# A change to a kernel

A Trainium2 kernel in Tile. Each change is traced through the code before it is run; then its result is given, and at the end why.

## The inputs

From the reference program:

~~~python
kernel_name = 'mk_sandwich_d1_jaxref_r4_343e3b'
_drawn_inputs = setup_inputs
def setup_inputs(seed: int=0):
    np.random.seed(seed)
    _w = jnp.asarray
    def _L0_attn_setup():
        import jax, jax.numpy as jnp
        import numpy as np
        H = 16
        G = 4
        THETA = 10000.0
        def _rope(x, cos, sin):
            x0 = x[..., ::2]
            x1 = x[..., 1::2]
            r0 = x0 * cos - x1 * sin
            r1 = x0 * sin + x1 * cos
            return jnp.stack([r0, r1], axis=-1).reshape(x.shape)
        key = jax.random.key(seed)
        ks = jax.random.split(key, 5)
        B, S, D = (2, 512, 256)
        return {'x': jax.random.normal(ks[0], (B, S, D), jnp.float32), 'Wq': jax.random.normal(ks[1], (D, D), jnp.float32) * 0.02, 'Wk': jax.random.normal(ks[2], (D, D // G), jnp.float32) * 0.02, 'Wv': jax.random.normal(ks[3], (D, D // G), jnp.float32) * 0.02, 'Wo': jax.random.normal(ks[4], (D, D), jnp.float32) * 0.02}
    _L0_attn_in = _L0_attn_setup()
    def _L0_ffn_setup():
        import jax, jax.numpy as jnp
        import numpy as np
        THRESH_FACTOR = 0.7
        def ternary_quantize(w):
            delta = THRESH_FACTOR * jnp.mean(jnp.abs(w))
            return jnp.where(w > delta, 1.0, jnp.where(w < -delta, -1.0, 0.0)).astype(w.dtype)
        key = jax.random.key(seed)
        k1, k2, k3 = jax.random.split(key, 3)
        B, S, D_IN, D_OUT = (8, 1024, 256, 256)
        inp = {'input': jax.random.normal(k1, (B, S, D_IN), dtype=jnp.float32), 'weight': jax.random.normal(k2, (D_OUT, D_IN), dtype=jnp.float32) * (1.0 / np.sqrt(D_IN)), 'alpha': jnp.ones((1,), dtype=jnp.float32), 'bias': jax.random.normal(k3, (D_OUT,), dtype=jnp.float32) * (1.0 / np.sqrt(D_IN))}
        return inp
    _L0_ffn_in = _L0_ffn_setup()
    _d = {'L0_attn_x': _L0_attn_in['x'], 'L0_attn_Wq': _L0_attn_in['Wq'], 'L0_attn_Wk': _L0_attn_in['Wk'], 'L0_attn_Wv': _L0_attn_in['Wv'], 'L0_attn_Wo': _L0_attn_in['Wo'], 'L0_ffn_weight': _L0_ffn_in['weight'], 'L0_ffn_alpha': _L0_ffn_in['alpha'], 'L0_ffn_bias': _L0_ffn_in['bias']}
    _x0 = _d['L0_attn_x']
    _d['L0_attn_x'] = jax.random.normal(jax.random.fold_in(jax.random.key(seed), 1), (8, 1024, 256), dtype=_x0.dtype)
    del _x0
    return _d
def setup_inputs(seed=0):
    import zlib
    import numpy as np
    out = dict(_drawn_inputs(seed))
    spreads = {}
    factors = {'L0_attn_Wq': 3.738, 'L0_attn_Wk': 3.697, 'L0_ffn_bias': 8.0}
    for name, (base, spread) in spreads.items():
        noise = np.random.default_rng([zlib.crc32(name.encode()), seed]).standard_normal(out[name].shape)
        drawn = base * np.exp(spread * noise) if base else spread * noise
        out[name] = jnp.asarray(drawn.astype(out[name].dtype))
    for name, factor in factors.items():
        out[name] = (out[name] * factor).astype(out[name].dtype)
    return out
~~~

## The kernel

This version passes the check below. Parts that the changes do not touch are left out, as marked.

~~~python
from contextlib import ExitStack
import concourse.bass as bass
import concourse.tile as tile
from concourse import mybir
from concourse.masks import make_identity
from concourse._compat import with_exitstack
F32 = mybir.dt.float32
F32R = mybir.dt.float32r
AF = mybir.ActivationFunctionType
ALU = mybir.AluOpType
AX = mybir.AxisListType
PSUM = bass.MemoryType.PSUM
DRAM = bass.MemoryType.DRAM
P = 128
H = 16
HKV = 4
G = H // HKV
HD = 16
UT = 4
UQ = UT * P
# ... lines 21 to 23 left out
def kernel_body(
    ctx: ExitStack,
    tc: tile.TileContext,
    x: bass.AP,
    w_q: bass.AP,
    w_k: bass.AP,
    w_v: bass.AP,
    w_o: bass.AP,
# ... lines 32 to 39 stand in the diff
    B, S, D = x.shape
    DK = HKV * HD
    ROT = D + DK
    QKV = ROT + DK
    ND = D // P
    NK = S // P
    UPB = S // UQ
    NU = B * UPB
    NROW = 3 * HD
# ... lines 49 to 51 left out
    const = ctx.enter_context(tc.tile_pool(name="const", bufs=1))
    xp = ctx.enter_context(tc.tile_pool(name="xp", bufs=2))
    small = ctx.enter_context(tc.tile_pool(name="small", bufs=4))
    work = ctx.enter_context(tc.tile_pool(name="work", bufs=2))
    qkp = ctx.enter_context(tc.tile_pool(name="qkp", bufs=1))
    ep = ctx.enter_context(tc.tile_pool(name="ep", bufs=4))
    avp = ctx.enter_context(tc.tile_pool(name="avp", bufs=5))
    tailp = ctx.enter_context(tc.tile_pool(name="tailp", bufs=1))
    dram = ctx.enter_context(tc.tile_pool(name="dram", bufs=3, space=DRAM))
    ps_mx = ctx.enter_context(tc.tile_pool(name="ps_mx", bufs=2, space=PSUM))
    ps_e = ctx.enter_context(tc.tile_pool(name="ps_e", bufs=3, space=PSUM))
    ps_av = ctx.enter_context(tc.tile_pool(name="ps_av", bufs=1, space=PSUM))
    def load_x(u, tag, bufs):
        b, half = divmod(u, UPB)
        t = xp.tile([P, UT, D], F32, tag=tag, name=f"{tag}_{u}", bufs=bufs)
        src = x[b, half * UQ : (half + 1) * UQ, :].rearrange("(t p) d -> p t d", p=P)
        for ts in (slice(0, 2), slice(2, 4)) if u == 0 else (slice(0, 4),):
# ... lines 69 to 71 left out
    ident = const.tile([P, P], F32, name="ident")
# ... lines 73 to 75 left out
    fill = const.tile([32, 2, P], F32, name="fill")
    for i, value in enumerate((0.0, -1.0)):
        nc.gpsimd.memset(fill[:, i, :], value)
    ident_r = const.tile([P, P], F32R, name="ident_r")
    nc.scalar.copy(ident_r, ident)
    wqkv = tailp.tile([P, ND, QKV], F32, tag="hl0", name="wqkv")
    for src, lo, n in ((w_q, 0, D), (w_k, D, DK), (w_v, ROT, DK)):
# ... lines 83 to 95 stand in the diff
    bias_bc = const.tile([P, D], F32, name="bias_bc")
    nc.sync.dma_start(out=bias_bc, in_=bias.partition_broadcast(P))
    alpha_bc = const.tile([P, 1], F32, name="alpha_bc")
    nc.sync.dma_start(out=alpha_bc, in_=alpha.partition_broadcast(P))
    k_st, v_aug, q_st = [], [], []
    for i in range(2):
        q_st.append(const.tile([P, G, 2, UQ], F32R, name=f"q_st{i}"))
    for i in range(3):
        k_st.append(const.tile([P, 2, S], F32R, name=f"k_st{i}"))
        v_aug.append(const.tile([P, NK, HKV, 32], F32, name=f"v_aug{i}"))
    def fill_rows(st, value, lo, n):
        width = st.shape[1] * st.shape[2] * (st.shape[3] if len(st.shape) > 3 else 1)
        for a in range(2):
            dst = st[64 * a + lo : 64 * a + lo + n].bitcast(F32)
            nc.sync.dma_start(
                out=dst.rearrange("p j c t -> p (j c t)" if len(st.shape) > 3 else "p c t -> p (c t)"),
                in_=fill_d[value : value + 1, 0:width].to_broadcast([n, width]),
            )
    def fill_constant_parts(i):
# ... lines 115 to 122 stand in the diff
        else:
            nc.scalar.copy(hi, src)
    def split_lo(eng, lo, src, hi):
        eng.tensor_tensor(lo, src, hi.bitcast(F32), ALU.subtract)
# ... lines 127 to 138 stand in the diff
            spare[0] += 1
            if spare[0] % 5 < 2:
                return ps_mx.tile(shape, dtype, tag="sm", name=name)
        return ps_e.tile(shape, dtype, tag="se", name=name)
    wt = const.tile([P, ND, D], F32R, name="wt")
    ffn = {}
    def measure():
        ffn["ones"] = work.tile([P, P], F32, tag="qt", name="ones")
        nc.gpsimd.memset(ffn["ones"], 1.0)
        ffn["w"] = tailp.tile([P, ND, D], F32, tag="a0", name="fw")
        nc.sync.dma_start(out=ffn["w"], in_=ffn_w.rearrange("(c p) d -> p c d", p=P))
    def add_up():
        part = ffn["part"] = small.tile([P, 1], F32, tag="part", name="part")
# ... lines 152 to 167 left out
        pt = psum([P, ND, D], "pt_w")
# ... lines 169 to 182 left out
        sc = small.tile([P, 2, 2], F32, tag="lnsc", name="lnsc")[:, :, :n]
# ... lines 184 to 187 left out
    def ln_apply(eng, dst, src, stats):
        mv, sc = stats
        for t in range(src.shape[1]):
# ... lines 191 to 194 left out
            eng.tensor_scalar(
                dst[:, t, :],
                src[:, t, :],
                sc[:, 0, t : t + 1] if eng is nc.gpsimd else mv[:, t, 0:1],
                sc[:, 1, t : t + 1],
                ALU.add if eng is nc.gpsimd else ALU.subtract,
# ... lines 201 to 226 stand in the diff
                self.xn = [xn[:, 2 * p : 2 * p + 2, :] for p in range(2)]
                self.xs = [xs[:, :, 2 * p : 2 * p + 2, :] for p in range(2)]
            else:
                self.xn = [
                    tailp.tile([P, 2, D], F32, tag=f"xn{p}", name=f"xn_{u}_{p}") for p in range(2)
                ]
                self.xs = [
                    ep.tile([P, 2, 2, D], F32R, tag="e", name=f"xs_{u}_{p}") for p in range(2)
                ]
        def stats(self, p):
            self.sc[p] = ln_stats(x_sb[self.u][:, 2 * p : 2 * p + 2, :])
        def norm(self, p, eng=None):
            src = x_sb[self.u][:, 2 * p : 2 * p + 2, :]
            ln_apply(eng or self.eng, self.xn[p], src, self.sc[p])
        def hi(self, p, eng=None):
            split_hi(eng or self.eng, self.xs[p][:, 0], self.xn[p])
        def lo(self, p):
            split_lo(self.eng, self.xs[p][:, 1], self.xn[p], self.xs[p][:, 0])
        def begin(self, p):
            self.stats(p)
            self.norm(p)
            self.hi(p)
# ... lines 249 to 337 stand in the diff
            for a in range(2):
                for band, l in enumerate((0, 0, 1)):
                    row = 64 * a + HD * band
                    nc.sync.dma_start(
# ... lines 342 to 366 stand in the diff
        nc.vector.tensor_scalar(shift, shift, -1.0, None, ALU.mult)
        return sel, selk, shift
# ... lines 369 to 385 stand in the diff
        def q(self, j, p):
# ... lines 387 to 399 stand in the diff
    def stack_queries(u):
        for a in range(2):
            for band, l in enumerate((0, 1, 0)):
# ... lines 403 to 412 stand in the diff
        if u < NU - 1:
            return q_st[u % 2][:, j, r2, :]
        return q_st[u % 2][:, :, r2, j * P : (j + 1) * P]
    def max_half(k, r2):
        i, m = divmod(k, NK)
        u = i // G
        ch, t = divmod(m, UT)
        queries = block_queries(i, r2)
        queries = queries[:, t * P : (t + 1) * P] if u < NU - 1 else queries[:, t]
# ... lines 422 to 424 left out
        sc = ps_mx.tile([P, 2, 512], F32, tag="sm", name=f"sm_{i}_{m}_{r2}")
# ... lines 426 to 441 left out
        hl = mhl[i] = small.tile([P, 2, 2, 2 * UT], F32R, tag="mhl", name=f"mhl_{i}")
        order = "(r t)" if i // G < NU - 1 else "(t r)"
        hi, lo = (hl[:, :, l].rearrange(f"p a {order} -> p t a r", r=2) for l in range(2))
        nc.vector.tensor_copy(hi, mc)
        nc.vector.tensor_tensor(lo, mc, hi.bitcast(F32), ALU.subtract)
    def shift_rows(i):
        hl = mhl.pop(i)
        pm = psum([8 * UT, P], f"pm_{i}", F32R)
        nc.tensor.transpose(pm, hl.rearrange("p a l x -> p (a l x)"), ident_r)
        mh = work.tile([8 * UT, P], F32, tag="mh", name=f"mh_{i}")
        nc.scalar.copy(mh, pm.bitcast(F32))
        n = 4 * UT
        for a in range(2):
            row = 64 * a + NROW
            dst = block_queries(i)[row : row + 2].bitcast(F32)
# ... lines 457 to 463 stand in the diff
        queries = block_queries(i, r2)
        e = es[n, r2] = ep.tile([P, 2, 512], F32, tag="e", name=f"e_{i}_{kt}_{r2}")
        late = n + LEAD >= NSTEP
        if late:
            sc2 = ps_mx.tile([P, 2, 512], F32, tag="sm", name=f"se_{i}_{kt}_{r2}")
        for a in range(2):
            rows = slice(64 * a, 64 * a + 64)
            if late:
                sc = sc2[:, a, :]
# ... lines 473 to 486 left out
    def av_step(n):
# ... lines 488 to 493 left out
        for r in (1, 2, 3, 0):
            nc.tensor.matmul(
# ... lines 496 to 499 left out
                stop=(kt == NK - 1),
            )
        if kt == NK - 1:
            a = av_sb[u, j] = avp.tile([P, UQ], F32, tag="avsb", name=f"avsb_{i}")
            if n < NSTEP - 1:
                nc.scalar.copy(a, av_ps[0])
            else:
# ... lines 507 to 512 stand in the diff
            self.u = u
            self.xr = load_x(u, "xr", 1)
            self.a, self.on, self.hl, self.xt, self.x1, self.sc = {}, {}, {}, {}, {}, {}
        def new(self, what, p):
            shape, dtype = ([P, 2, 2, D], F32R) if what == "hl" else ([P, 2, D], F32)
            return tailp.tile(shape, dtype, tag=f"{what}{p}", name=f"{what}_{self.u}_{p}")
        def eng(self, p):
# ... lines 520 to 555 stand in the diff
                split_hi(nc.gpsimd, hl[:, 0], self.on[p])
# ... lines 557 to 569 stand in the diff
            x1 = self.x1[p] = self.new("x1", p)
            ln_apply(self.eng(p), x1, self.a[p], self.sc[p])
            self.eng(p).tensor_tensor(x1, x1, self.xr[:, self.tiles(p), :], ALU.add)
        def norm(self, p):
            self.on[p] = self.new("xn", p)
            ln_apply(self.eng(p), self.on[p], self.x1[p], self.sc[p])
        def stats_a(self, p):
            self.sc[p] = ln_stats(self.a[p])
            self.add(p)
        def stats_x(self, p):
            self.sc[p] = ln_stats(self.x1[p])
            self.norm(p)
            self.split(p)
        def stats_f(self, p):
            self.sc[p] = ln_stats(self.a[p])
            self.end(p)
        def ffn(self, p):
# ... lines 587 to 595 stand in the diff
                nc.scalar.activation(f, pf, AF.Identity, scale=alpha_bc)
                eng.tensor_tensor(f, f, bias, ALU.add)
            else:
                eng.scalar_tensor_tensor(f, pf, alpha_bc, bias, ALU.mult, ALU.add)
        def end(self, p):
            u, f = self.u, self.a[p]
            ln_apply(self.eng(p), f, f, self.sc[p])
            self.eng(p).tensor_tensor(f, self.x1[p], f, ALU.add)
            b, half = divmod(u, UPB)
            tiles = out[b, half * UQ : (half + 1) * UQ, :].rearrange("(t p) d -> p t d", p=P)
            nc.sync.dma_start(out=tiles[:, self.tiles(p), :], in_=f)
    class LastTail(Tail):
        width = 1
        def __init__(self, u):
            super().__init__(u)
            self.xn = qkp.tile([P, UT, D], F32, tag="xn", name="xn_last", bufs=2)
        def new(self, what, p):
            i = (B - 3) % 3 if what == "x1" else (B - 2) % 3
            if what == "xn":
                return self.xn[:, p : p + 1]
            if what == "hl":
                tile = k_st[i][:, p // 2, (p % 2) * 2 * D : (p % 2 + 1) * 2 * D]
                return tile.rearrange("p (l t d) -> p l t d", l=2, t=1)
            return v_aug[i][:, 2 * p : 2 * p + 2].rearrange("p t r d -> p (t r d)").unsqueeze(1)
        def eng(self, p):
# ... lines 621 to 632 stand in the diff
        sf = sa
        def sx(self, p):
            self.sc[p] = ln_stats(self.x1[p])
        def warm(self, n):
            for _ in range(n):
                nc.tensor.matmul(self.junk, ident_r, k_st[1][:, 0, :UQ], start=True, stop=True)
    todo = {}
    def at(step, f, *args):
        assert step >= -START
        todo.setdefault(step, []).append((f, args))
    projects, tails = {}, {}
    def begin_project(u):
        projects[u] = Project(u, nc.gpsimd)
    def begin_tail(u):
        tails[u] = Tail(u) if u < NU - 1 else LastTail(u)
    def part(of, u, name, *args):
        getattr(of[u], name)(*args)
# ... lines 650 to 665 stand in the diff
        (21, "n", 1), (22, "x", 0), (23, "o", 1), (23, "ffn", 0), (24, "attn", 1),
        (25, "stats_a", 1), (25, "stats_f", 0), (26, "n", 2), (27, "stats_x", 1), (28, "o", 2),
        (29, "attn", 2), (29, "x", 1), (30, "stats_a", 2), (30, "ffn", 1), (31, "stats_f", 1),
# ... lines 669 to 684 stand in the diff
        return lambda: getattr(projects[0], name)(*args)
    def second(name, *args):
        return lambda: getattr(projects[1], name)(*args)
# ... lines 688 to 719 stand in the diff
    for u in range(3, NU):
        start = SPU * (u - 3)
# ... lines 722 to 730 stand in the diff
    for u in range(2, NU):
        at(SPU * (u - 1) + 1, stack_queries, u)
    for u in range(NU - 1):
        start = SPU * (u + 1)
        at(start + 1, begin_tail, u)
        for k, *p in T_PARTS:
            at(start + k, part, tails, u, *p)
# ... lines 738 to 743 left out
        first, end = halves_by(n - 1), halves_by(n)
# ... lines 745 to 769 left out
    due, picks = [], []
    with tc.manual_schedule(engines={E.PE, E.DVE, E.Activation, E.Pool}):
        sels = row_pickers()
        warm.append(ps_av.tile([P, UQ], F32, tag="av", name="warm"))
        keep_warm(11)
        p0 = projects[0] = Project(0, nc.vector)
# ... lines 776 to 789 stand in the diff
        load(2)
# ... lines 791 to 820 stand in the diff
            step(n)
    with tc.manual_schedule(engines={E.PE, E.DVE}):
        for n in range(2, NSTEP + 1):
            step(n)
        assert not todo and not due
    spare[0] = 1
    with tc.manual_schedule(engines={E.PE, E.DVE, E.Activation, E.Pool}):
        last = tails[NU - 1]
        last.junk = ps_av.tile([P, UQ], F32, tag="av", name="junk")
        for name, p in (
# ... lines 831 to 833 left out
            ("stats_f", 3),
        ):
            getattr(last, name)(p)
def _tables(S, D, DK):
    import numpy as np
    inv = np.float32(1.0) / np.float32(10000.0) ** (
# ... lines 840 to 852 stand in the diff
    "L0_attn_Wk",
    "L0_attn_Wv",
    "L0_attn_Wo",
    "L0_ffn_weight",
    "L0_ffn_alpha",
    "L0_ffn_bias",
]
def kernel(**inputs):
    import numpy as np
    import concourse.bacc as bacc
    from concourse.bass_utils import run_bass_kernel_spmd
# ... lines 864 to 871 stand in the diff
        args.append(
            nc.dram_tensor(
                f"in_{name}", a.shape, mybir.dt.from_np(a.dtype), kind="ExternalInput"
            ).ap()
        )
    args.append(nc.dram_tensor("out_x", shape, F32, kind="ExternalOutput").ap())
# ... lines 878 to 881 left out
~~~

## The check

Each version is built for the chip and then run in the instruction-level simulator with its race detector on. The run must end, and the outputs must be finite and agree with the reference within bounds. A version can fail by a data race, a semaphore race, a deadlock, NaN or inf, wrong values, a read of memory that it has not written, or a refusal by the build. The simulator fills memory that was never written with NaN and refuses most reads of bytes that still belong to an earlier tile. Tile gives a tile its slot at its first write; tiles of one tag take their slots in the order in which the code first writes them, while other ready work may be reordered; a deadlock over slots is found when the kernel is built.

## Change 1, to the kernel above

~~~diff
--- before.py
+++ after.py
@@ -32,8 +32,10 @@
     ffn_w: bass.AP,
     alpha: bass.AP,
     bias: bass.AP,
-    cos: bass.AP,
-    sin: bass.AP,
+    cos_q: bass.AP,
+    sin_q: bass.AP,
+    cos_k: bass.AP,
+    sin_k: bass.AP,
     out: bass.AP,
 ):
     nc = tc.nc
@@ -83,13 +85,16 @@
         nc.sync.dma_start(
             out=wqkv[:, :, lo : lo + n], in_=src.rearrange("(c p) n -> p c n", p=P)
         )
-    cos_sb = const.tile([P, NK, ROT // 2], F32, name="cos_sb")
-    sin_sb = const.tile([P, NK, ROT], F32, name="sin_sb")
+    cos_q_sb, sin_q_sb = (const.tile([P, S], F32, name=f"{n}_q_sb") for n in ("cos", "sin"))
+    cos_k_sb = const.tile([P, NK, DK // 2], F32, name="cos_k_sb")
+    sin_k_sb = const.tile([P, NK, DK], F32, name="sin_k_sb")
+    nc.sync.dma_start(out=cos_k_sb, in_=cos_k)
+    nc.sync.dma_start(out=sin_k_sb, in_=sin_k)
     fill_d = dram.tile([2, 32 * P], F32, tag="fill", name="fill_d", bufs=1)
     for half in range(UPB):
-        ts = slice(half * UT, (half + 1) * UT)
-        nc.sync.dma_start(out=cos_sb[:, ts, :], in_=cos[:, ts, :])
-        nc.sync.dma_start(out=sin_sb[:, ts, :], in_=sin[:, ts, :])
+        tok = slice(half * UQ, (half + 1) * UQ)
+        nc.sync.dma_start(out=cos_q_sb[:, tok], in_=cos_q[:, tok])
+        nc.sync.dma_start(out=sin_q_sb[:, tok], in_=sin_q[:, tok])
         if half == 0:
             nc.sync.dma_start(out=fill_d.rearrange("i (p c) -> p i c", p=32), in_=fill)
             x_sb[1] = load_x(1, "x", 2)
@@ -115,8 +120,6 @@
         if i > 0:
             fill_rows(k_st[i], 1, NROW, 64 - NROW)
         nc.gpsimd.memset(v_aug[i], 1.0)
-        if i == 1:
-            fill_rows(q_st[i], 0, NROW, 64 - NROW)
     def split_hi(eng, hi, src):
         if eng is nc.gpsimd:
             eng.tensor_scalar(hi, src, 1.0, 0.0, ALU.mult, ALU.add)
@@ -127,12 +130,12 @@
     def split(eng, hi, lo, src):
         split_hi(eng, hi, src)
         split_lo(eng, lo, src, hi)
-    def split_weights(w, name, eng=None):
-        parts = [const.tile(list(w.shape), F32R, name=name + l) for l in "hl"]
-        split_hi(eng, parts[0], w)
-        yield parts
-        split_lo(nc.gpsimd, parts[1], w, parts[0])
-        yield
+    def parts_of(w, name):
+        return [const.tile(list(w.shape), F32R, name=name + l) for l in "hl"]
+    def by_pairs(w):
+        return w[:, :, :D].rearrange("p c (m e) -> p c e m", e=2)
+    def by_place(w):
+        return w[:, :, :D].rearrange("p c (e m) -> p c e m", e=2)
     spare = [1]
     def psum(shape, name, dtype=F32):
         if spare[0]:
@@ -201,26 +204,33 @@
                 ALU.mult,
             )
     def transposed(src, tag, name, copy=nc.scalar.copy):
-        pt = psum([P, 2, ND, P], f"pt_{name}", F32R)
+        pt = psum([P, ND, 2 * P], f"pt_{name}", F32R)
         for t in range(2):
             for c in range(ND):
-                nc.tensor.transpose(pt[:, t, c, :], src[:, t, c * P : (c + 1) * P], ident_r)
-        dst = work.tile([P, 2, ND, P], F32R, tag=tag, name=name)
+                nc.tensor.transpose(
+                    pt[:, c, t * P : (t + 1) * P], src[:, t, c * P : (c + 1) * P], ident_r
+                )
+        dst = work.tile([P, ND, 2 * P], F32R, tag=tag, name=name)
         copy(dst, pt.bitcast(F32))
         return dst
     TERMS = ((0, 0), (0, 1), (1, 0))
-    def product(out, xt, t, w, terms=TERMS):
+    def chunk(part, c):
+        return part[c] if isinstance(part, list) else part[:, c]
+    def product(out, left, right, terms=TERMS):
         steps = [(i, j, c) for i, j in terms for c in range(ND)]
         for k, (i, j, c) in enumerate(steps):
             nc.tensor.matmul(
-                out, xt[i][:, t, c, :], w[j][:, c, :], start=(k == 0), stop=(k == len(steps) - 1)
-            )
+                out, chunk(left[i], c), chunk(right[j], c), start=(k == 0), stop=(k == len(steps) - 1)
+            )
+    def columns(parts, lo, n=P):
+        return [part[:, :, lo : lo + n] for part in parts]
     dq = {}
     class Project:
         def __init__(self, u, eng):
             self.u, self.eng = u, eng
             self.b, self.half = divmod(u, UPB)
-            self.xt, self.sc, self.rot, self.hl = {}, {}, None, {}
+            self.xt, self.sc, self.hl = {}, {}, {}
+            self.q_rot = self.k_rot = None
             if u not in (1, 2):
                 xn = qkp.tile([P, UT, D], F32, tag="xn", name=f"xn_{u}", bufs=2)
                 xs = qkp.tile([P, 2, UT, D], F32R, tag="hl", name=f"xs_{u}")
@@ -249,89 +259,92 @@
             self.lo(p)
         def x(self, p, l):
             self.xt[p, l] = transposed(self.xs[p][:, l], f"xt{l}", f"xt{l}_{self.u}_{p}")
-        def product(self, t):
-            u, ts = self.u, self.half * UT + t
-            if self.rot is None:
-                self.rot = qkp.tile([P, UT, ROT], F32, tag="xn", name=f"rot_{u}", bufs=2)
-            pq = psum([P, QKV], f"pq_{u}_{t}")
-            product(pq, [self.xt[t // 2, l] for l in range(2)], t % 2, wqkv_s)
-            nc.scalar.copy(self.rot[:, t, :], pq[:, :ROT])
+        def kv(self, p):
+            u, ts = self.u, slice(self.half * UT + 2 * p, self.half * UT + 2 * p + 2)
+            if self.k_rot is None:
+                self.k_rot = qkp.tile([P, UT, DK], F32, tag="k_rot", name=f"k_rot_{u}")
+            pkv = psum([P, 2, 2, DK], f"pkv_{u}_{p}")
+            xt = [self.xt[p, l] for l in range(2)]
+            for t in range(2):
+                product(pkv[:, t], columns(xt, t * P), columns(wqkv_s, D, 2 * DK))
+            nc.scalar.copy(self.k_rot[:, 2 * p : 2 * p + 2, :], pkv[:, :, 0, :])
             nc.scalar.copy(
                 v_aug[self.b % 3][:, ts, :, 0:HD],
-                pq[:, ROT:].rearrange("p (r d) -> p r d", d=HD),
-            )
-        def rotate(self, t, n=1, lo=0, hi=ROT, eng=None):
-            eng, ts = eng or self.eng, slice(self.half * UT + t, self.half * UT + t + n)
-            rot = self.rot[:, t : t + n, lo:hi]
-            t2 = work.tile([P, n, hi - lo], F32, tag="t2", name=f"t2_{self.u}_{t}_{lo}", bufs=3)
+                pkv[:, :, 1, :].rearrange("p t (r d) -> p t r d", d=HD),
+            )
+        def rotate_k(self, eng=None):
+            eng, ts = eng or self.eng, slice(self.half * UT, (self.half + 1) * UT)
+            rot = self.k_rot
+            t2 = work.tile([P, UT, DK], F32, tag="t2k", name=f"t2k_{self.u}", bufs=1)
             for e in range(2):
                 eng.tensor_tensor(
-                    t2[:, :, e::2], rot[:, :, 1 - e :: 2], sin_sb[:, ts, lo + e : hi : 2], ALU.mult
+                    t2[:, :, e::2], rot[:, :, 1 - e :: 2], sin_k_sb[:, ts, e::2], ALU.mult
                 )
             pairs = rot.rearrange("p t (i e) -> p t i e", e=2)
-            eng.tensor_tensor(
-                pairs,
-                pairs,
-                cos_sb[:, ts, lo // 2 : hi // 2]
-                .unsqueeze(3)
-                .to_broadcast([P, n, (hi - lo) // 2, 2]),
-                ALU.mult,
-            )
+            cos = cos_k_sb[:, ts].unsqueeze(3).to_broadcast([P, UT, DK // 2, 2])
+            eng.tensor_tensor(pairs, pairs, cos, ALU.mult)
             eng.tensor_tensor(rot, rot, t2, ALU.add)
-        def p(self, t):
-            self.product(t)
-            self.rotate(t)
-        def parts(self, what):
-            if what not in self.hl:
-                if what == "q":
-                    t = qkp.tile([P, 2, ND, UQ], F32R, tag="hl", name=f"hlq_{self.u}")
-                elif self.u == 1:
-                    t = ep.tile([DK, 2, UQ], F32R, tag="e", name=f"hlk_{self.u}")
-                else:
-                    t = qkp.tile([DK, 2, UQ], F32R, tag="hlk", name=f"hlk_{self.u}")
-                self.hl[what] = t
-            return self.hl[what]
-        def split(self, dst, pt, name, eng):
-            if eng is not nc.vector:
-                qt = work.tile([P, UQ], F32, tag="qt", name=name)[: pt.shape[0]]
-                if len(pt.shape) == 3:
-                    qt = qt.rearrange("p (c k) -> p c k", c=ND)
-                nc.scalar.copy(qt, pt)
-                pt = qt
-            split(eng, dst[:, 0], dst[:, 1], pt)
+        def split_k(self, eng=None):
+            eng = eng or self.eng
+            self.k_parts = qkp.tile([P, UT, 2, DK], F32R, tag="k_parts", name=f"ks_{self.u}")
+            split(eng, self.k_parts[:, :, 0], self.k_parts[:, :, 1], self.k_rot)
+        def k(self):
+            pt = psum([P, UQ], f"ptk_{self.u}", F32R)
+            for t in range(UT):
+                nc.tensor.transpose(
+                    pt[:, t * P : (t + 1) * P],
+                    self.k_parts[:, t].rearrange("p l d -> p (l d)"),
+                    ident_r,
+                )
+            self.hl["k"] = qkp.tile([P, UQ], F32R, tag="hlk", name=f"hlk_{self.u}", bufs=2)
+            nc.scalar.copy(self.hl["k"], pt.bitcast(F32))
+        def q_product(self, p):
+            if self.q_rot is None:
+                self.q_rot = qkp.tile([P, 2, UQ], F32, tag="xn", name=f"q_rot_{self.u}", bufs=2)
+            pq = psum([P, 2, 2 * P], f"pq_{self.u}_{p}")
+            for e in range(2):
+                product(pq[:, e], columns(wqkv_s, e * P), [self.xt[p, l] for l in range(2)])
+            nc.scalar.copy(self.q_rot[:, :, self.tokens(p)], pq)
+        def tokens(self, p):
+            return slice(2 * p * P, 2 * (p + 1) * P)
+        def rotate_q(self, p, eng=None):
+            eng = eng or self.eng
+            ts = slice(self.half * UQ + 2 * p * P, self.half * UQ + 2 * (p + 1) * P)
+            rot = self.q_rot[:, :, self.tokens(p)]
+            t2 = work.tile([P, 2, 2 * P], F32, tag="t2", name=f"t2_{self.u}_{p}")
+            for dst, table in ((t2, sin_q_sb), (rot, cos_q_sb)):
+                factor = table[:, ts].unsqueeze(1).to_broadcast([P, 2, 2 * P])
+                eng.tensor_tensor(dst, rot, factor, ALU.mult)
+            eng.tensor_tensor(rot[:, 0], rot[:, 0], t2[:, 1], ALU.subtract)
+            eng.tensor_tensor(rot[:, 1], rot[:, 1], t2[:, 0], ALU.add)
+        def split_q(self, p, eng=None):
+            if "q" not in self.hl:
+                self.hl["q"] = qkp.tile([P, 2, 2, UQ], F32R, tag="hl", name=f"hlq_{self.u}")
+            hi, lo = (self.hl["q"][:, l, :, self.tokens(p)] for l in range(2))
+            split(eng or self.eng, hi, lo, self.q_rot[:, :, self.tokens(p)])
         def q(self, p):
-            u = self.u
-            pt = psum([P, ND, 2 * P], f"ptq_{u}_{p}")
-            for c in range(ND):
-                for t in range(2):
-                    nc.tensor.transpose(
-                        pt[:, c, t * P : (t + 1) * P],
-                        self.rot[:, 2 * p + t, c * P : (c + 1) * P],
-                        ident,
-                    )
-            tok = slice(2 * p * P, 2 * (p + 1) * P)
-            self.split(self.parts("q")[:, :, :, tok], pt, f"qt_{u}_{p}", self.eng)
-        def k(self, eng=None):
-            u = self.u
-            pt = psum([DK, UQ], f"ptk_{u}")
-            for t in range(UT):
-                nc.tensor.transpose(pt[:, t * P : (t + 1) * P], self.rot[:, t, D:ROT], ident)
-            self.split(self.parts("k"), pt, f"kt_{u}", eng or self.eng)
+            self.q_product(p)
+            self.rotate_q(p)
+            self.split_q(p)
         def q_to_dram(self):
-            dq[self.u] = dram.tile([2, P, ND, UQ], F32, tag="dq", name=f"dq_{self.u}")
-            nc.sync.dma_start(
-                out=dq[self.u].rearrange("l p c t -> p l c t"),
-                in_=self.parts("q").bitcast(F32),
-            )
+            dq[self.u] = dram.tile([2, D, UQ], F32, tag="dq", name=f"dq_{self.u}")
+            rows = dq[self.u].rearrange("l (b c i e) t -> l c b i (e t)", c=2, e=2, i=HD // 2)
+            for l in range(2):
+                for c in range(2):
+                    src = self.hl["q"][64 * c : 64 * (c + 1), l].rearrange("p e t -> p (e t)")
+                    nc.sync.dma_start(out=rows[l, c], in_=src.bitcast(F32))
         def k_and_dram(self):
             self.k()
             self.k_over_dram()
             self.q_to_dram()
+        def rotate_split_k(self):
+            self.rotate_k()
+            self.split_k()
         def k_over_dram(self):
             u = self.u
             dk = dram.tile([2, DK, UQ], F32, tag="dk", name=f"dk_{u}")
             nc.sync.dma_start(
-                out=dk.rearrange("l p t -> p l t"), in_=self.parts("k").bitcast(F32)
+                out=dk.rearrange("l p t -> (l p) t"), in_=self.hl["k"].bitcast(F32)
             )
             keys = slice(self.half * UQ, (self.half + 1) * UQ)
             src = dk.rearrange("l (r a d) t -> a l d r t", a=2, d=HD)
@@ -342,25 +355,22 @@
                         out=k_st[self.b % 3][row : row + HD, :, keys].bitcast(F32), in_=src[a, l]
                     )
     def row_pickers():
-        sel = tailp.tile([P, 2, G, P], F32R, tag="hl1", name="sel")
-        nc.vector.memset(sel.bitcast(F32), 0.0)
-        rows = sel.rearrange("p l j (a b d) -> p l j a b d", a=2, d=HD)
-        eye = ident.rearrange("p (a j d) -> p j a d", a=2, d=HD)
-        for j in range(G):
-            nc.vector.tensor_copy(
-                rows[:, 0, j, :, 0:3:2, :],
-                eye[:, j].unsqueeze(2).to_broadcast([P, 2, 2, HD]),
-            )
-            nc.vector.tensor_copy(rows[:, 1, j, :, 1, :], eye[:, j])
-        selk = tailp.tile([DK, 2, 2, P], F32R, tag="a0", name="selk")
-        nc.vector.memset(selk.bitcast(F32), 0.0)
-        rows = selk.rearrange("p l r (a b d) -> p l r a b d", a=2, d=HD)
-        eye = ident[:DK, :DK].rearrange("p (r a d) -> p r a d", a=2, d=HD)
-        for r in range(2):
-            nc.vector.tensor_copy(
-                rows[:, 0, r, :, 0:2, :], eye[:, r].unsqueeze(2).to_broadcast([DK, 2, 2, HD])
-            )
-            nc.vector.tensor_copy(rows[:, 1, r, :, 2, :], eye[:, r])
+        room = q_st[1].rearrange("p j c t -> p (j c t)")
+        n = 4 * G * P
+        sel = room[:, :n].rearrange("p (l e j x) -> p l e j x", l=2, e=2, j=G)
+        selk = room[:, n : n + 2 * P].rearrange("p (r x) -> p r x", r=2)
+        nc.vector.memset(room[:, : n + 2 * P].bitcast(F32), 0.0)
+        half = small.tile([P, P // 2], F32, tag="half", name="half", bufs=1)
+        nc.vector.tensor_tensor(half, ident[:, : P // 2], ident[:, P // 2 :], ALU.add)
+        eye = half.rearrange("p (a j d) -> p j a d", a=2, j=G)
+        for e in range(2):
+            for band, l in enumerate((0, 1, 0)):
+                rows = sel[:, l, e].rearrange("p j (a b d e) -> p j a b d e", a=2, e=2, d=HD // 2)
+                nc.vector.tensor_copy(rows[:, :, :, band, :, e], eye)
+        eye = ident.rearrange("p (l r a d) -> p l r a d", l=2, r=2, a=2)
+        for band, l in enumerate((0, 0, 1)):
+            rows = selk.rearrange("p r (a b d) -> p r a b d", a=2, d=HD)
+            nc.vector.tensor_copy(rows[:, :, :, band, :], eye[:, l])
         shift = const.tile([P, 1], F32, name="shift")
         rows = ident.rearrange("p (a d) -> p a d", a=2)[:, :, NROW:]
         nc.vector.tensor_reduce(shift, rows, AX.XY, ALU.add)
@@ -369,17 +379,9 @@
     class PickRows:
         def __init__(self, sels):
             self.sel, self.selk, self.shift = sels
-        def picked(self, weights, parts, name):
-            ps = psum([P, UQ], name)
-            for l in range(2):
-                nc.tensor.matmul(ps, weights[l], parts[l], start=(l == 0), stop=(l == 1))
-            return ps
         def k(self, u, r):
-            ps = self.picked(
-                [self.selk[:, l, r, :] for l in range(2)],
-                [projects[u].parts("k")[:, l, :] for l in range(2)],
-                f"pk_{u}_{r}",
-            )
+            ps = psum([P, UQ], f"pk_{u}_{r}")
+            nc.tensor.matmul(ps, self.selk[:, r], projects[u].hl["k"], start=True, stop=True)
             nc.scalar.activation(
                 k_st[0][:, r, u * UQ : (u + 1) * UQ], ps, AF.Identity, bias=self.shift
             )
@@ -387,13 +389,14 @@
             ps = psum([P, ND, 2 * P], f"pqs_{j}_{p}")
             tok = slice(2 * p * P, 2 * (p + 1) * P)
             for c in range(ND):
-                for l in range(2):
+                rows = slice(64 * c, 64 * (c + 1))
+                for k, (l, e) in enumerate(((0, 0), (0, 1), (1, 0), (1, 1))):
                     nc.tensor.matmul(
                         ps[:, c],
-                        self.sel[:, l, j, :],
-                        projects[0].parts("q")[:, l, c, tok],
-                        start=(l == 0),
-                        stop=(l == 1),
+                        self.sel[rows, l, e, j, :],
+                        projects[0].hl["q"][rows, l, e, tok],
+                        start=(k == 0),
+                        stop=(k == 3),
                     )
             copy = nc.vector.tensor_copy if j == p == 0 else nc.scalar.copy
             copy(q_st[0][:, j, :, tok], ps)
@@ -403,10 +406,9 @@
                 row = 64 * a + HD * band
                 nc.sync.dma_start(
                     out=q_st[u % 2][row : row + HD].bitcast(F32),
-                    in_=dq[u][l, 64 * a : 64 * a + 64].rearrange("(j d) c t -> d j c t", d=HD),
+                    in_=dq[u][l].rearrange("(a j c d) t -> a d j c t", c=ND, a=2, j=G)[a],
                 )
-        if u > 1:
-            fill_rows(q_st[u % 2], 0, NROW, 2)
+        fill_rows(q_st[u % 2], 0, NROW, 64 - NROW if u == 1 else 2)
     mx = {}
     def block_queries(i, r2=slice(None)):
         u, j = divmod(i, G)
@@ -457,7 +459,7 @@
             if len(dst.shape) == 4:
                 dst = dst.rearrange("l j c t -> l (j c) t")
             nc.sync.dma_start(out=dst, in_=mh[n * a : n * a + n, :])
-    es, av_ps, av_sb = {}, {}, {}
+    es, av_ps, av_sb, d_av = {}, {}, {}, {}
     def exp_half(n, r2):
         i, kt = divmod(n, NK)
         ks = k_st[(i // G // UPB) % 3]
@@ -507,6 +509,10 @@
                 half = UQ // 2
                 nc.scalar.copy(a[:, :half], av_ps[0][:, :half])
                 nc.vector.tensor_copy(a[:, half:], av_ps[0][:, half:])
+            if u < NU - 1:
+                if j == 0:
+                    d_av[u] = dram.tile([2, 2, HKV, 32, UQ], F32, tag="d_av", name=f"d_av_{u}")
+                nc.sync.dma_start(out=d_av[u][j // 2, j % 2], in_=a)
     class Tail:
         width = 2
         def __init__(self, u):
@@ -520,36 +526,26 @@
             return nc.gpsimd
         def copy(self, p):
             return nc.scalar.copy
-        def queries(self, j, t):
-            return av_sb[self.u, j][:, t * P : (t + 1) * P]
         def tiles(self, p):
             return slice(self.width * p, self.width * (p + 1))
-        def normed(self, t):
-            u = self.u
-            p, k = divmod(t, self.width)
-            pt = psum([P, G, HKV, 32], f"po_{u}_{t}")
-            for j in range(G):
-                nc.tensor.transpose(
-                    pt[:, j].rearrange("p r d -> p (r d)"), self.queries(j, t), ident
-                )
-            if self.eng(p) is nc.gpsimd:
-                po = work.tile([P, G, HKV, 32], F32, tag="qt", name=f"pos_{u}_{t}")
-                nc.scalar.copy(po, pt)
-                pt = po
-            rec = small.tile([P, G, HKV], F32, tag="rec", name=f"rec_{u}_{t}")
-            nc.vector.reciprocal(rec, pt[:, :, :, HD])
-            if k == 0:
-                self.on[p] = self.new("xn", p)
-            nc.vector.tensor_tensor(
-                self.on[p][:, k, :].rearrange("p (r j d) -> p j r d", r=HKV, d=HD),
-                pt[:, :, :, 0:HD],
-                rec.unsqueeze(3).to_broadcast([P, G, HKV, HD]),
-                ALU.mult,
-            )
-        def n(self, t):
-            self.normed(t)
-            if t % self.width == self.width - 1:
-                self.split(t // self.width)
+        def fetch(self):
+            for c in range(2):
+                self.on[c], self.a[c] = self.new("xn", c), self.new("a", c)
+                for dst, lo in ((self.on[c], 0), (self.a[c], HD)):
+                    nc.sync.dma_start(
+                        out=dst.rearrange("p t d -> p (t d)"),
+                        in_=d_av[self.u][c, :, :, lo : lo + HD].rearrange("h r d t -> (h r) d t"),
+                    )
+        def o(self, c):
+            nc.vector.reciprocal(self.a[c], self.a[c])
+            nc.gpsimd.tensor_tensor(self.on[c], self.on[c], self.a[c], ALU.mult)
+            self.split(c)
+        def heads(self, t):
+            tok = slice(t * P, (t + 1) * P)
+            return [
+                [self.hl[c][:, l].rearrange("p t d -> p (t d)")[:, tok] for c in range(2)]
+                for l in range(2)
+            ]
         def split(self, p):
             hl = self.hl[p] = self.new("hl", p)
             if self.eng(p) is nc.gpsimd:
@@ -557,13 +553,12 @@
             else:
                 self.copy(p)(hl[:, 0], self.on[p])
             split_lo(self.eng(p), hl[:, 1], self.on[p], hl[:, 0])
-        def o(self, p, l):
+        def x(self, p, l):
             self.xt[p, l] = transposed(self.hl[p][:, l], f"ot{l}", f"ot{l}_{self.u}_{p}")
-        x = o
         def attn(self, p):
             pa = psum([P, self.width, D], f"pa_{self.u}_{p}")
             for t in range(self.width):
-                product(pa[:, t, :], [self.xt[p, l] for l in range(2)], t, wo_s)
+                product(pa[:, t, :], self.heads(self.width * p + t), wo_s)
             self.a[p] = self.new("a", p)
             self.copy(p)(self.a[p], pa)
         def add(self, p):
@@ -587,9 +582,8 @@
             eng = self.eng(p)
             pf = psum([P, self.width, D], f"pf_{self.u}_{p}")
             for t in range(self.width):
-                product(
-                    pf[:, t, :], [self.xt[p, l] for l in range(2)], t, [wt], ((0, 0), (1, 0))
-                )
+                xt = columns([self.xt[p, l] for l in range(2)], t * P)
+                product(pf[:, t, :], xt, [wt], ((0, 0), (1, 0)))
             f = self.a[p] = self.new("a", p)
             bias = bias_bc.unsqueeze(1).to_broadcast([P, self.width, D])
             if eng is nc.gpsimd:
@@ -621,12 +615,34 @@
             return nc.vector if p else nc.gpsimd
         def copy(self, p):
             return nc.vector.tensor_copy if p == 1 else nc.scalar.copy
-        def queries(self, j, t):
-            return av_sb[self.u, t][:, j * P : (j + 1) * P]
+        def heads(self, t):
+            return [self.xt[t, l] for l in range(2)]
+        def n(self, t):
+            pt = psum([P, G, HKV, 32], f"po_{self.u}_{t}")
+            for j in range(G):
+                nc.tensor.transpose(
+                    pt[:, j].rearrange("p r d -> p (r d)"),
+                    av_sb[self.u, t][:, j * P : (j + 1) * P],
+                    ident,
+                )
+            if self.eng(t) is nc.gpsimd:
+                po = work.tile([P, G, HKV, 32], F32, tag="qt", name=f"pos_{self.u}_{t}")
+                nc.scalar.copy(po, pt)
+                pt = po
+            rec = small.tile([P, G, HKV], F32, tag="rec", name=f"rec_{self.u}_{t}")
+            nc.vector.reciprocal(rec, pt[:, :, :, HD])
+            self.on[t] = self.new("xn", t)
+            nc.vector.tensor_tensor(
+                self.on[t][:, 0, :].rearrange("p (j r d) -> p j r d", r=HKV, d=HD),
+                pt[:, :, :, 0:HD],
+                rec.unsqueeze(3).to_broadcast([P, G, HKV, HD]),
+                ALU.mult,
+            )
+            self.split(t)
         def o(self, p):
             xt = transposed(self.hl[p][:, :, 0, :], "ot0", f"ot_{self.u}_{p}", self.copy(p))
             for l in range(2):
-                self.xt[p, l] = xt[:, l : l + 1]
+                self.xt[p, l] = xt[:, :, l * P : (l + 1) * P]
         x = o
         def sa(self, p):
             self.sc[p] = ln_stats(self.a[p])
@@ -650,16 +666,17 @@
     wo_s = []
     def prepare_wo():
         wo = tailp.tile([P, ND, D], F32, tag="hl1", name="wo")
-        nc.sync.dma_start(out=wo, in_=w_o.rearrange("(c p) n -> p c n", p=P))
-        halves = split_weights(wo, "wo", nc.gpsimd)
-        wo_s.extend(next(halves))
-        next(halves)
+        rows = w_o.rearrange("(r c h d) n -> h r d c n", r=HKV, c=2, h=2)
+        for i in range(2 * HKV):
+            nc.sync.dma_start(out=wo[HD * i : HD * (i + 1)], in_=rows[i // HKV, i % HKV])
+        wo_s.extend(parts_of(wo, "wo"))
+        split(nc.gpsimd, *wo_s, wo)
     def load(u):
         x_sb[u] = load_x(u, "x", 2)
     P_PARTS = (
         (6, "begin", 0), (10, "begin", 1),
-        (12, "x", 0, 0), (13, "x", 0, 1), (15, "x", 1, 0), (16, "x", 1, 1), (24, "p", 0),
-        (25, "p", 1), (26, "p", 2), (27, "p", 3), (28, "q", 0), (31, "q", 1), (32, "k_and_dram"),
+        (12, "x", 0, 0), (13, "x", 0, 1), (15, "x", 1, 0), (16, "x", 1, 1), (24, "kv", 0),
+        (25, "kv", 1), (26, "rotate_split_k"), (27, "q", 0), (29, "q", 1), (31, "k_and_dram"),
     )
     L_PARTS = (
         (12, "n", 0), (13, "o", 0), (15, "attn", 0), (16, "stats_a", 0), (19, "stats_x", 0),
@@ -669,16 +686,15 @@
     )
     LATE = {6: 14, 10: 16, 12: 17, 13: 18, 15: 20, 16: 21}
     T_PARTS = (
-        (1, "n", 0), (2, "n", 1), (3, "o", 0, 0), (4, "o", 0, 1), (5, "n", 2), (7, "n", 3),
-        (8, "attn", 0), (9, "stats_a", 0), (9, "o", 1, 0), (10, "o", 1, 1), (11, "attn", 1),
-        (13, "stats_a", 1), (14, "stats_x", 0), (17, "stats_x", 1), (17, "x", 0, 0),
-        (18, "x", 0, 1), (19, "ffn", 0), (20, "x", 1, 0), (21, "stats_f", 0), (21, "x", 1, 1),
-        (23, "ffn", 1), (25, "stats_f", 1),
+        (1, "fetch"), (3, "o", 0), (5, "o", 1), (8, "attn", 0), (9, "attn", 1),
+        (10, "stats_a", 0), (11, "stats_a", 1), (15, "stats_x", 0), (17, "stats_x", 1),
+        (17, "x", 0, 0), (18, "x", 0, 1), (19, "ffn", 0), (20, "x", 1, 0), (21, "stats_f", 0),
+        (21, "x", 1, 1), (23, "ffn", 1), (25, "stats_f", 1),
     )
     warm = []
     def keep_warm(n):
         for _ in range(n):
-            nc.tensor.matmul(warm[0], ident_r, sels[0][:, 0], start=True, stop=True)
+            nc.tensor.matmul(warm[0], ident_r, sels[0][:, 0, 0], start=True, stop=True)
     x_parts = [p for _, *p in P_PARTS[2:6]]
     pick = lambda name, *args: getattr(picks[0], name)(*args)
     def first(name, *args):
@@ -688,32 +704,30 @@
     def third(name, *args):
         return lambda: getattr(projects[2], name)(*args)
     for k, fs in enumerate((
-        [second("x", 1, 0), second("x", 0, 1), first("q", 1), second("product", 0),
-         second("x", 1, 1)],
-        [second("product", 1), second("rotate", 0, 2, D, ROT), (pick, "q", 0, 1),
-         second("product", 2), second("rotate", 2, 1, D, ROT), third("stats", 1),
-         second("product", 3), second("rotate", 3, 1, D, ROT, nc.vector)],
-        [second("k", nc.vector), (keep_warm, 2), second("rotate", 0, 1, 0, D)],
-        [(pick, "k", 1, r) for r in range(2)] + [(keep_warm, 2), third("norm", 0, nc.scalar),
-         third("hi", 0, nc.scalar), second("rotate", 1, 1, 0, D)],
-        [(pick, "q", 1, 0), (pick, "q", 1, 1), (keep_warm, 2), third("lo", 0),
+        [second("x", 0, 1), second("x", 1, 1), second("kv", 0), first("split_q", 1, nc.gpsimd)],
+        [second("kv", 1), (pick, "q", 0, 1), second("rotate_k"), third("stats", 1)],
+        [second("split_k"), (keep_warm, 2), third("norm", 0, nc.scalar),
+         third("hi", 0, nc.scalar)],
+        [second("k"), (pick, "k", 1, 0), (pick, "k", 1, 1), third("lo", 0),
+         second("q_product", 0)],
+        [(pick, "q", 1, 0), (pick, "q", 1, 1), second("q_product", 1),
          third("norm", 1, nc.scalar), third("hi", 1, nc.scalar), third("lo", 1),
          (fill_constant_parts, 1)],
-        [third("x", 0, 0), (pick, "q", 2, 0), (pick, "q", 2, 1), second("rotate", 2, 1, 0, D)],
-        [third("x", 0, 1), third("x", 1, 0), (pick, "q", 3, 0), second("rotate", 3, 1, 0, D)],
-        [third("x", 1, 1), third("product", 0)],
-        [third("product", 1), (pick, "q", 3, 1)],
-        [third("product", 2), third("rotate", 0)],
-        [third("product", 3), third("rotate", 1)],
-        [second("q", 0)],
-        [second("q", 1), second("q_to_dram"), third("rotate", 2)],
-        [third("rotate", 3)],
-        [(fill_constant_parts, 2), (stack_queries, 1)],
+        [third("x", 0, 0), (pick, "q", 2, 0), (pick, "q", 2, 1)],
+        [third("x", 0, 1), third("x", 1, 0), (pick, "q", 3, 0)],
+        [third("x", 1, 1), (pick, "q", 3, 1)],
+        [second("rotate_q", 0)],
+        [second("split_q", 0)],
+        [third("kv", 0), second("rotate_q", 1)],
+        [third("kv", 1), second("split_q", 1), second("q_to_dram")],
+        [third("rotate_split_k"), (stack_queries, 1)],
+        [third("k"), third("k_over_dram")],
+        [(fill_constant_parts, 2)],
         [],
         [third("q", 0)],
         [],
         [third("q", 1)],
-        [third("k_and_dram")],
+        [third("q_to_dram")],
     )):
         for f in fs:
             at(k - START, *(f if isinstance(f, tuple) else (f,)))
@@ -722,9 +736,11 @@
         late = 10 if u == 3 else 0
         at(start - 3 + late, load, u)
         if u == 3:
-            for k, stage in ((7, measure), (9, prepare_wo), (11, add_up), (13, threshold), (15, ternarize)):
+            for k, stage in (
+                (7, measure), (9, prepare_wo), (11, add_up), (13, threshold), (15, ternarize),
+                (22, transpose_ternary),
+            ):
                 at(k, stage)
-            at(22, transpose_ternary)
         at(start + 3 + late, begin_project, u)
         for k, *p in P_PARTS:
             at(start + (LATE.get(k, k) if u == 3 else k), part, projects, u, *p)
@@ -776,14 +792,16 @@
         p1 = projects[1] = Project(1, nc.gpsimd)
         for p in range(2):
             p0.stats(p)
-        halves = split_weights(wqkv, "wqkv")
-        wqkv_s = next(halves)
+        wqkv_s = parts_of(wqkv, "wqkv")
+        nc.scalar.copy(by_place(wqkv_s[0]), by_pairs(wqkv))
+        nc.scalar.copy(wqkv_s[0][:, :, D:], wqkv[:, :, D:])
         for p in range(2):
             p0.norm(p)
             p0.hi(p)
         for p in range(2):
             p0.lo(p)
-        next(halves)
+        split_lo(nc.gpsimd, wqkv_s[1][:, :, D:], wqkv[:, :, D:], wqkv_s[0][:, :, D:])
+        split_lo(nc.gpsimd, by_place(wqkv_s[1]), by_pairs(wqkv), by_place(wqkv_s[0]))
         fill_constant_parts(0)
         for p in range(2):
             p1.stats(p)
@@ -791,30 +809,30 @@
         p2 = projects[2] = Project(2, nc.gpsimd)
         for p in x_parts:
             part(projects, 0, *p)
-        for t in range(UT):
-            p0.product(t)
+        p0.kv(0)
+        p0.kv(1)
+        p0.q_product(0)
+        p0.rotate_k()
+        p0.split_k()
+        p0.q_product(1)
+        p0.k()
+        p0.rotate_q(0)
+        p0.rotate_q(1, nc.gpsimd)
+        p1.norm(0, nc.scalar)
         keep_warm(4)
-        p0.rotate(0, 1, 0, D)
-        p0.rotate(0, 3, D, ROT)
-        p0.rotate(3, 1, D, ROT, nc.gpsimd)
-        p0.rotate(1, 1, 0, D)
-        p0.rotate(3, 1, 0, D, nc.gpsimd)
-        p0.rotate(2, 1, 0, D)
-        p1.norm(0, nc.scalar)
-        p0.k()
-        p0.q(0)
-        keep_warm(4)
+        p0.split_q(0)
         p1.hi(0, nc.scalar)
         p1.norm(1)
         p1.lo(0)
         spare[0] = 0
         picks.append(PickRows(sels))
-        p1.x(0, 0)
         picks[0].k(0, 0)
         picks[0].q(0, 0)
         picks[0].k(0, 1)
+        p1.x(0, 0)
         p1.hi(1, nc.scalar)
         p1.lo(1)
+        p1.x(1, 0)
         keep_warm(4)
         p2.stats(0)
         for n in range(-START, 2):
@@ -840,13 +858,11 @@
         np.arange(0, D, 2, dtype=np.float32) / np.float32(D)
     )
     ang = np.arange(S, dtype=np.float32)[:, None] * inv[None, :]
-    ang = np.concatenate([ang] + [ang[:, : HD // 2]] * (DK // HD), axis=1)
     c, s = np.cos(ang), np.sin(ang)
-    sin = np.stack([-s, s], axis=-1).reshape(S, D + DK)
-    return [
-        np.ascontiguousarray(a.reshape(S // P, P, -1).transpose(1, 0, 2)).astype(np.float32)
-        for a in (c, sin)
-    ]
+    ck, sk = (np.concatenate([t[:, : HD // 2]] * (DK // HD), axis=1) for t in (c, s))
+    sk = np.stack([-sk, sk], axis=-1).reshape(S, DK)
+    of_k = [t.reshape(S // P, P, -1).transpose(1, 0, 2) for t in (ck, sk)]
+    return [np.ascontiguousarray(t).astype(np.float32) for t in (c.T, s.T, *of_k)]
 _INS = [
     "L0_attn_x",
     "L0_attn_Wq",
@@ -864,8 +880,9 @@
     nc = bacc.Bacc("TRN2", target_bir_lowering=False, num_devices=1)
     given = {name: np.ascontiguousarray(inputs[name]) for name in _INS}
     shape = given["L0_attn_x"].shape
-    cos, sin = _tables(shape[1], shape[2], given["L0_attn_Wk"].shape[1])
-    given["rope_cos"], given["rope_sin"] = cos, sin
+    tables = _tables(shape[1], shape[2], given["L0_attn_Wk"].shape[1])
+    for name, table in zip(("cos_q", "sin_q", "cos_k", "sin_k"), tables):
+        given[f"rope_{name}"] = table
     arrays, args = {}, []
     for name, a in given.items():
         arrays[f"in_{name}"] = a
~~~

### Trace

1. Hunks in order.
- Signature, tables: four rope tables; `cos_q_sb`, `sin_q_sb` [128,1024], `cos_k_sb` [128,8,32], `sin_k_sb` [128,8,64].
- `fill_constant_parts` loses the `q_st[1]` fill; `stack_queries` gains it for u == 1.
- `parts_of`, `by_pairs`, `by_place`: Wq columns reordered by even/odd.
- `transposed` gives [P,ND,256]; `product` takes left and right.
- `Project`: `kv`, `rotate_k`, `split_k`, `k`, `q_product`, `rotate_q`, `split_q`; tags k_rot, k_parts, t2k, hlk (bufs 2), xn, hl, t2; `dq` [2,256,512]; `dk`.
- `row_pickers`: `sel`, `selk` now live in `q_st[1]`.
- `PickRows`: one matmul for k, four per c for q on rows 64c.
- `d_av` DRAM tile; `Tail.fetch`, `o`, `heads`; `LastTail.n`; `prepare_wo` row order.
- Step tables, prologue, `_tables`.

2. Query layout. `by_place` puts Wq column 2m+e at place 128e+m, so `q_rot[m, e]` is feature 2m+e. `c.T` row m holds angle m. `rot0 = x0·cos − t2[:,1]` with `t2[:,1]` = x1·sin, and `rot1 = x1·cos + x0·sin`. `t2` is formed before `rot` is scaled, since the loop lists `(t2, sin_q_sb)` first. This matches `_rope`. The 1/sqrt scale and the score lines are left out.

3. Does `q_to_dram` build? `rows` is `"l (b c i e) t -> l c b i (e t)"`: b=8, e stride 512, t stride 1, so (e t) merges to 1024. `rows[l, c]` has shape [8,8,1024] and `src` [64,1024]: equal element counts, different rank. `shift_rows` in the passing version sends `mh[n*a : n*a+n]` [16,128] to a [2,2,512] view, so printed code already mixes ranks; the builder's rule is not printed. Source partition 64c+8b+i lands at row 32b+16c+2i+e. `stack_queries` reads row 128a+32j+16c+d, so b=4a+j, d=2i+e. `q_st[64a+band, j, c]` then holds feature 128c+64a+16j+d, head 8c+4a+j, kv head 2c+a. `dk` is read as `(r a d)`, kv head 2r+a, so they pair for r=c.

4. Pickers. `half[p,x]` is 1 at x = p mod 64, split a·32+j·8+d. `sel[:, l, e]` columns are a·64+b·16+2d+e with b=4 bands; bands 0,1,2 take l = 0,1,0. For c, partition 64c+32a+8j+i is feature 128c+64a+16j+2i+e and goes to row 64a+16·band+2i+e, the layout of step 3. The four (l,e) matmuls add disjoint columns; band 3 stays zero from the memset. `hlk` partition is 64l+32r+16a+d, and `eye[:, l]` uses that split with bands (0,0,1). `dk "(l p) t"` agrees. Room used is 2048+256 of 4096 columns.

5. PSUM hazard in `PickRows.q`. `ps` is [128,2,256] fp32, 2048 bytes, one bank. For c=0 the operands are `sel[0:64]`, `hl["q"][0:64]`; for c=1 they start at partition 64. The Trainium skill, TensorE: Matmul & The Clock Gate, says the row position follows the operands' start partition, so these are two row tiles, each with K=64 and M=128, writing all four quadrants. Trip j=0, p=0: four matmuls write `ps[:, 0]` (bytes 0–1023), then the c=1, k=0 matmul writes `ps[:, 1]` (bytes 1024–2047) as the direct PE neighbour. Nothing is traced between them, and both are TensorE writes, so no data dependency yields a wait. The Trainium skill, PSUM — Partial Sum Buffer, says different row tiles cannot access one bank together, that software must synchronise them, and that such writes raise the collision error from 4 columns up; here N=256. Tile gives two TensorE writes to one bank queue order only. Before the change both c groups used all 128 rows, so the hazard is new. The printed `exp_half` avoids it: `sc2[:, a, :]` of [P,2,512] gives each 64-row slice its own bank. The first call, `picks[0].q(0, 0)`, is in the prologue, and all eight (j,p) calls repeat the pattern.

6. Written-bits in that bank. c=1's `start=True` clears bits over the bank, but c=0's group has been fully issued, and matmuls complete in program order. Data stays. In `kv`, `pkv` is 1024 bytes with groups t=0 then t=1 of six full-row matmuls; `pq` is 2048 bytes with e=0 then e=1. No group is interleaved with another. `pkv[:, t]` is a contiguous [P,2,64] against 128 moving columns.

7. Is `sel` overwritten while needed? Last readers: `(pick,"q",3,1)` at k=7, `keep_warm` at k=2. `stack_queries(1)` is at k=12, after `second("q_to_dram")` at k=11, and Tile orders the DMA behind the PE reads of `q_st[1]`. It writes rows 0–47 and 64–111 and fills 48–63 and 112–127, all 128 rows. Lines 745–769 are left out. `sel` is written through vector copies and read as F32R, as before.

8. Tag "hl" (1 slot, 8192 bytes both uses): xs_0, hlq_0 (prologue, after the xs_0 transposes), hlq_1 at k=9 after the last pick at k=7, hlq_2 at k=16 after the DMA at k=11. Tag "xn" (2 slots): xn_0, q_rot_0, q_rot_1 (k=3, xn_0 free), q_rot_2 (k=16, q_rot_0 freed at k=0). For u≥3, q_rot at 27 follows xn, hlq follows the last `x` at 16 (21 for u=3).

9. Tags xt0, xt1 (2 slots). xt0_1_0 and xt0_1_1 follow both `p0.q_product` calls. `third("x",0,0)` at k=5 follows `second("q_product",1)` at k=4. Project 2 holds four until k=18; project 3's first `x` is at step 17, which is k=17+START; START is left out, and the old table needed only k=10. That slot question stays open. Tag hlk has 2 slots: hlk_0 is read in the prologue, hlk_1 at k=3, hlk_2 at k=13. k_rot and k_parts are each consumed before the next project writes.

10. Tail. `d_av[u][j//2, j%2]` [4,32,512] takes all 128 rows of `a`. `fetch` puts partition 64h+16r+d from j=2c+h; rows 16–31 carry the ones-columns of `v_aug`, hence denominators. Head 4r+j is Wo row 64r+32c+16h+d, which is `"(r c h d)"`, loaded at partition 16(4h+r). `LastTail.n` orders columns 64j+16r+d, so chunk c, partition 64h+16r+d: the same. `fetch` is at start+2 in effect of order (start+1, after `begin_tail`); whether the last `av_step` of u is traced earlier depends on left-out lines. `attn(0)` replaces `a[0]` after `o(0)` read it; gpsimd touches SBUF only.

11. Space per partition. Tables go from 15360 to 11264 bytes; k_rot, k_parts, t2k add 4096; hlk stays 4096; t2 goes from about 3840 to 4096; `half` adds 256. Net growth is under 1 KiB.

12. Weighing. Layouts, slots and written-bits close in steps 2–4 and 6–10. The open build matters are the DMA ranks of step 3 and the xt slots of step 9, neither shown to fail. The one fault the printed lines show is step 5: two row tiles writing one PSUM bank back to back with no wait, present on every schedule and first met at `picks[0].q(0, 0)`. The forecast is a PSUM bank conflict, provided the check reports that pair; otherwise the values would come out right.

Verdict before the run: it fails with a data race (chance of passing: 30 in 100).

### Result

The version failed with a data race.

~~~text
PsumBankConflict: PSUM bank conflict (core 0): PE WRITE(pqs_0_0_363) and the earlier PE WRITE(pqs_0_0_363) both use PSUM bank 6, partitions 0-31, and nothing orders them: the earlier instruction is PE instruction #88 and engine PE is only synchronized with PE instructions through #79. PSUM collision: two Tensor Engine matmuls from different row tiles (stationary operands at SBUF partitions 0 and 64, tiling mode 64x128) write the same PSUM bank quadrant (partitions 0-127 and 0-127) without ordering. The PE array runs different row tiles of one tiling mode concurrently; on trn2 this is NRT error 1004 (PSUM_COLLISION) at 4 or more fp32 columns per matmul and silently wrong sums at 1-2 columns.
Prior Instruction I-367 :  PE Matmult out=[dt.float32@pqs_0_0_363_set:[[512, 128], [1, 256]]] in=[dt.float32r@hlq_0_353_set+1536:[[2048, 64], [1, 256]], dt.float32r@q_st1_128_set+1536:[[4096, 64], [1, 128]]] start_tensor_calc=False stop_tensor_calc=True tile_size=(64, 128) tile_position=(0, 0) 
Current Instruction I-368 :  PE Matmult out=[dt.float32@pqs_0_0_363_set+256:[[512, 128], [1, 256]]] in=[dt.float32r@hlq_0_353_set+131072:[[2048, 64], [1, 256]], dt.float32r@q_st1_128_set+262144:[[4096, 64], [1, 128]]] start_tensor_calc=True stop_tensor_calc=False tile_size=(64, 128) tile_position=(64, 0) 
~~~

## Trying a fix

Step 5 of the trace found this fault. Prior I-367 ends the c=0 group on stationary rows from partition 0; current I-368 opens c=1 at partition 64, output +256, in the same tile `pqs_0_0_363`, bank 6. Giving each c its own `psum` tile separates the banks and keeps `sel` as laid out.

~~~diff
--- before.py
+++ after.py
@@ -387,11 +387,12 @@
             )
         def q(self, j, p):
-            ps = psum([P, ND, 2 * P], f"pqs_{j}_{p}")
+            copy = nc.vector.tensor_copy if j == p == 0 else nc.scalar.copy
             tok = slice(2 * p * P, 2 * (p + 1) * P)
             for c in range(ND):
                 rows = slice(64 * c, 64 * (c + 1))
+                ps = psum([P, 2 * P], f"pqs_{j}_{p}_{c}")
                 for k, (l, e) in enumerate(((0, 0), (0, 1), (1, 0), (1, 1))):
                     nc.tensor.matmul(
-                        ps[:, c],
+                        ps,
                         self.sel[rows, l, e, j, :],
                         projects[0].hl["q"][rows, l, e, tok],
@@ -399,6 +400,5 @@
                         stop=(k == 3),
                     )
-            copy = nc.vector.tensor_copy if j == p == 0 else nc.scalar.copy
-            copy(q_st[0][:, j, :, tok], ps)
+                copy(q_st[0][:, j, c, tok], ps)
     def stack_queries(u):
         for a in range(2):
~~~

Two live tiles never share a bank, and a slot of `se` is reused only after its copy, which waits for its matmuls. Each call takes two of the three one-bank slots instead of one; each is drained by a copy traced right after its group, so no slot deadlock is expected. Bank count stays the same and the values are unchanged. The remaining risk is a later fault that the early stop hid, in the new tail or the left-out lines. Chance of passing: 82 in 100.

The patched version passed the check.

The run confirms separate banks for the two row tiles, and that no second fault stops this version in the simulator; the patched version was not run on a chip. This cures the fault rather than quieting the check, and the trace's selector layout stays. It gives up one copy for both `c` groups: each call now makes two copies and takes two PSUM tiles. The late `exp_half` already gives each 64-row slice its own bank, so no other printed place needs mending.

## Why change 1 failed

The rule that decides comes from the Trainium skill, PSUM — Partial Sum Buffer: matmuls from different row tiles of one tiling mode may not write one bank in the same 32-partition quadrant at the same time, and software must order them. Disjoint columns do not help, and queue order between two such writes is not enough. A chip would be harmed too, since these matmuls are wider than 4 columns. Before the change `self.sel[:, l, j, :]` gave both groups all 128 rows, hence one row tile.

The trace in hindsight. Step 5 decided it and holds, down to the first call.

Step 9, "holds four until k=18", is false: the p=0 pair is last read by `third("q", 0)` at k=16, and two remain until k=18. Step 10, "`fetch` is at start+2", is false: `(1, "fetch")` puts it at start+1. Step 11, "Net growth is under 1 KiB", finds growth where there is none: it leaves out tag xn, whose two slots shrink from 5120 bytes (`rot_{u}`) to 4096 each, so with its other figures the space falls by 1536 bytes.

Steps 3, 7, 9 and 10 rested on an unprinted builder rule or left-out lines. The failing version was built and simulated, so the mixed-rank DMAs and the xt slots pass the build. The patched version keeps those lines, and its pass closes the layouts and the `fetch` order for the simulator.

To carry over. When a change slices matmul operands so that they start at different partitions (0 and 64 here), count the bytes of the PSUM tile they write. Outputs of different row tiles of one tiling mode in the same 32-partition quadrant need separate banks, or a wait or an explicit drain between them, even where their columns are disjoint.
